# A change to a kernel

A Trainium2 kernel in raw Bass. Each change is traced through the code before it is run; then its result is given, and at the end why.

## The inputs

The reference program's inputs, by name, type and shape:

~~~text
x: float32 [4, 512, 512]
fside_BxS2xS2_0: float32 [4, 512, 512]
ctx_1024: float32 [4, 512, 256]
L0_attn_in_proj_weight: float32 [2048, 512]
L0_attn_conv1d_weight: float32 [1024, 1, 4]
L0_attn_x_proj_weight: float32 [160, 1024]
L0_attn_dt_proj_weight: float32 [1024, 128]
L0_attn_dt_proj_bias: float32 [1024]
L0_attn_A_log: float32 [1024, 16]
L0_attn_D: float32 [1024]
L0_attn_out_proj_weight: float32 [512, 1024]
L0_ffn_gate_w: float32 [16, 512]
L0_ffn_w1: float32 [16, 128, 512]
L0_ffn_w2: float32 [16, 512, 128]
L0_ffn_w3: float32 [16, 128, 512]
L0_ffn_ws_gate: float32 [512, 512]
L0_ffn_ws_up: float32 [512, 512]
L0_ffn_ws_down: float32 [512, 512]
L0_ffn_shared_gate_w: float32 [1, 512]
~~~

## The kernel

This version passes the check below. Parts that the changes do not touch are left out, as marked.

~~~python
from contextlib import ExitStack
import numpy as np
import concourse.bass as bass
from concourse import mybir
F32 = mybir.dt.float32
BF16 = mybir.dt.bfloat16
U32 = mybir.dt.uint32
ALU = mybir.AluOpType
ACT = mybir.ActivationFunctionType
AX = mybir.AxisListType
P = 128
B = 4
T = 512
D = 512
DI = 1024
NS = 16
DTR = 128
TAPS = 4
INT = 256
NE = 16
NSH = 4
TT = T // P
KD = D // P
NBLK = DI // P
UNITS = NBLK * NS
PAIRS = UNITS // 2
# ... lines 27 to 63 left out
TAIL = 8
LOGITS_AT = 2
ROUTE_AT = 5
ROUTE_EXP_AT = 6
ROUTE_PROB_AT = 8
RANK_AT = 14
# ... lines 70 to 85 stand in the diff
        def sb(name, shape, dt=F32):
            return ctx.enter_context(nc.sbuf_tensor(name, shape, dt))
        def sem(name):
            return ctx.enter_context(nc.semaphore(name))
        bc_dram = nc.dram_tensor("bc_dram", (2 * NS, T), F32, kind="Internal").ap()
        xs_dram = nc.dram_tensor("xs_dram", (ROUTED * P, D), F32, kind="Internal").ap()
# ... lines 92 to 102 left out
        dtb = sb("dtb", [P, NBLK])
# ... lines 104 to 110 left out
        x2 = sb("x2", [P, TT, D])
        x3T = sb("x3T", [P, KD, T])
        delta = sb("delta", [P, NBLK, T])
        u = sb("u", [P, NBLK, T])
        zg = sb("zg", [P, NBLK, T])
        BB = sb("BB", [P, NS, T])
        CB = sb("CB", [P, NS, T])
        du = sb("du", [P, 2, T])
# ... lines 119 to 121 left out
        xn = sb("xn", [P, TT, D])
        xT = sb("xT", [P, KD, T])
        hm = sb("hm", [P, 2, T])
        st = sb("st", [P, TT, 6])
        mv = sb("mv", [P, TT, 2])
        rstd = sb("rstd", [P, TT])
# ... lines 128 to 131 left out
        tw = sb("tw", [P, 2, TT])
# ... lines 133 to 140 left out
        guw = CB[:, 0:4, :]
        zb = BB[:, 4:8, :].rearrange("p a b -> p (a b)").bitcast(BF16)
        q_rows = [zb[:, 0:2048], zb[:, 2048:4096]]
        zb = CB[:, 4:8, :].rearrange("p a b -> p (a b)").bitcast(BF16)
        q_cols = [zb[:, 0:2048], zb[:, 2048:4096]]
        x1n = BB[:, 8:12, :]
        dnw = CB[:, 8:10, :].rearrange("p a (b i) -> p (a b) i", b=2)
        dnwT = CB[:, 10:12, :]
        hth = BB[:, 12:14, :].rearrange("p a (b i) -> p (a b) i", b=2)
# ... lines 150 to 155 stand in the diff
        xs = hm
        xsT = [xT[:, i, :].rearrange("p (k t) -> p k t", k=KD) for i in range(2)]
        ys = [xT[:, 2 + i, :] for i in range(2)]
        back = [[ew_up.rearrange("p s d -> p (s d)")[:, t * D:(t + 1) * D] for t in range(TT)],
# ... lines 160 to 174 left out
        sp_e = [pairs[:, i, :] for i in range(4)]
        sp_w = [late_pairs[:, i, :] for i in range(4)]
        sp_ln = [work[:, 4096 + i * T:4096 + (i + 1) * T] for i in range(4)]
        bank = [ctx.enter_context(nc.psum_tensor(f"bank{i}", [P, 512], F32)) for i in range(8)]
        acc = bank[0:4]
# ... lines 180 to 183 left out
        def rows_bank(r):
            return bank[1] if r < 2 else bank[0]
        def width(v):
            return TH if v < SHARED else P
        R = bank[4:7]
        Y = bank[7]
        S = {n: sem(n) for n in (
# ... lines 191 to 197 stand in the diff
            "x_res o_used xw_in var_ready rstd_ready xn_ready tr_done xc_ps s_arg s_pow diag_ready sbc_ps "
            "rinv_ready wdiag_ready mg_ready wsc_ps wsc_ready q_ready qT_ps qT_ready lin_ps h_ready hth_ready "
            "a_ready x3_ready lg_ps ex_arg ex_ready "
            "linkA linkAN linkLN linkX linkG linkO linkS").split()}
# ... lines 202 to 207 left out
        def wait(eng, name, value):
            if value > 0:
                eng.wait_ge(S[name], value)
        class Chain:
            def __init__(self, eng, name, base):
                self.eng, self.sem, self.base, self.n = eng, S[name], base, 0
            def mark(self, ins):
                self.n += 1
                ins.then_inc(self.sem, 1)
            def wait(self):
                self.eng.wait_ge(self.sem, self.base + self.n)
            def __call__(self, ins):
                self.mark(ins)
                self.wait()
# ... lines 222 to 225 left out
        def _(sp):
            def batch_x(b):
                return x[b].rearrange("(t p) d -> p t d", p=P)
            def load_x(b):
                if b >= 2:
                    sp.wait_ge(S["scattered"], 16 * 2 * TT * (b - 1))
                else:
                    wait(sp, "a_tr_done", TT * b)
                sp.dma_start(xn[:], batch_x(b)).then_inc(S["x_in"], 16)
            def weight(kind, b, i):
# ... lines 236 to 239 left out
                src = {"xi": w_in[i], "z": w_in[i + NBLK], "o": out_w[i]}[kind]
                sp.dma_start(wst[:, n % W_RING, :], src).then_inc(w_in_s[n % W_RING], 16)
# ... lines 242 to 244 left out
            def load_res(b):
                sp.wait_ge(S["dbu_ready"], PAIRS * b + PAIRS - 2)
                sp.dma_start(x1n, batch_x(b)).then_inc(S["x_res"], 16)
# ... lines 248 to 272 left out
            def load_up(be, w):
# ... lines 274 to 278 left out
                sp.dma_start(ew_up[:, n % UP_RING, :], expert(be, w)[:, 0:2 * D]).then_inc(up_in[n % UP_RING], 16)
            def load_down(be, w):
# ... lines 281 to 283 left out
                else:
                    wait(sp, "mix_done", 2 * TT * be)
                sp.dma_start(ew_dn[:, n % DOWN_RING, :], expert(be, w)[:, 2 * D:3 * D]
                             ).then_inc(down_in[n % DOWN_RING], 16)
            def load_rows(be, r):
# ... lines 289 to 291 left out
                elif be > 0:
                    sp.wait_ge(S["mix_done"], 2 * TT * be)
                sp.dma_start(xs[:, n % 2, :], xs_dram[r * P:(r + 1) * P, :]).then_inc(xs_in[n % 2], 16)
            def store_rows(be, r):
                n = ROUTED * be + r
                sp.wait_ge(S["y_ready"], n + 1)
                if r == 0:
                    wait(sp, "ys_back", 16 * 2 * TT * be)
                sp.dma_start(ys_dram[r * P:(r + 1) * P, :], ys[n % 2]).then_inc(ys_out[n % 2], 16)
            def load_first_experts(be):
                for w in range(UP_RING):
                    load_up(be, w)
                for w in range(DOWN_RING):
                    load_down(be, w)
            def load_experts(be):
# ... lines 307 to 312 left out
                sp.wait_ge(S["dl_ps"], NBLK * min(be + 2, B))
# ... lines 314 to 326 left out
            for dst, src in ((cw, conv_w), (dtb, dt_b), (dsk, d_skip), (A_sb, a_log), (xpw, xp_w),
                             (dtw, dt_w), (gatew, gate_w)):
                sp.dma_start(dst[:], src).then_inc(S["const_in"], 16)
# ... lines 330 to 336 stand in the diff
                bc_rows(b)
                wait(sp, "q_ready", 4 * TT * (b - 1) + 2 * TT)
                broadcast(b, 0)
                weights("z", b, 4, NBLK)
                wait(sp, "lin_ps", 2 * TT * b)
                broadcast(b, 1)
                weights("o", b, 0, 4)
                wait(sp, "linkO", 3 * TT * b)
# ... lines 345 to 350 stand in the diff
                    sp.wait_ge(S["zeros"], 1)
                    for r in range(ROUTED):
                        sp.dma_start(xs_dram[r * P:(r + 1) * P, :], x3T[:, 0, :]).then_inc(S["xs_zeroed"], 16)
                weights("o", b, 4, NBLK - 1)
                load_gate_up(b)
                if b + 1 < B:
# ... lines 357 to 364 left out
            sp.wait_ge(S["out_done"], 16 * B)
        @block.gpsimd
        def _(pool):
# ... lines 368 to 383 left out
            def power(ready, value, dst, src, exponent, done):
                pool.wait_ge(S[ready], value)
                nc.gpsimd.tensor_tensor(dst, src, exponent, ALU.pow).then_inc(S[done], 1)
            def head(a):
                power("a_var_ready", a + 1, rstd[:], mv[:, :, 1], halfpow[:, 1, :], "a_rstd_ready")
            def norm(l):
                power("var_ready", l + 1, rstd[:], mv[:, :, 1], halfpow[:, 1, :], "rstd_ready")
# ... lines 391 to 413 stand in the diff
                    pool.wait_ge(S["u_ready"], NBLK * b + j + 1)
                    wait(pool, "dbu_ready", PAIRS * b + NS // 2 * (j - 1))
                    nc.gpsimd.tensor_tensor(du[:, j % 2, :], delta[:, j, :], u[:, j, :], ALU.mult
                                            ).then_inc(S["du_ready"], 1)
                def chunk(k):
                    j, n0 = k // (NS // 2), 2 * (k % (NS // 2))
                    pool.wait_ge(S["du_ready"], NBLK * b + j + 1)
# ... lines 421 to 427 stand in the diff
                def pair(m):
                    lo, hi = prod[2 * (m % PAIR_SLOTS)], prod[2 * (m % PAIR_SLOTS) + 1]
                    pool.wait_ge(S["prod_done"], UNITS * b + 2 * m + 2)
                    nc.gpsimd.tensor_tensor(lo, lo, hi, ALU.add).then_inc(S["pair_ready"], 1)
                def scatter(i, t):
                    be = b - 1
                    if i == 0 and t == 0:
                        pool.wait_ge(S["route_done"], 2 * (be + 1))
                        pool.wait_ge(S["xn_ready"], TT * 2 * (be + 1))
# ... lines 437 to 441 left out
                    nc.gpsimd.indirect_dma_start(xs_dram[:, :], bass.IndirectOffsetOnAxis(ap=posi[:, i, t:t + 1], axis=0),
                                                 xn[:, t, :], None).then_inc(S["scattered"], 16)
                def gather(i, t):
# ... lines 445 to 451 left out
                    nc.gpsimd.indirect_dma_start(back[1 - i][t], None, ys_dram[:, :],
                                                 bass.IndirectOffsetOnAxis(ap=posi[:, i, t:t + 1], axis=0)
                                                 ).then_inc(S["ys_back"], 16)
                for k in range(PAIRS + TAIL):
                    if scan and k < PAIRS:
                        if k == 0:
                            du_block(0)
# ... lines 459 to 464 stand in the diff
                        for i in range(2):
                            for t in range(TT):
                                if k == SCATTER_AT + i:
                                    scatter(i, t)
                                if k == GATHER_AT + i:
# ... lines 470 to 479 left out
        def _(sc):
            def head(a, t):
                sc.wait_ge(S["a_tr_done"], TT * a + t + 1)
                if a > 1 and t == 0:
                    sc.wait_ge(S["gu_done"], VISITS * (a - 1))
                    for s in range(2):
                        sc.wait_ge(ys_out[s], 16 * ring_uses(a - 1, s))
                nc.scalar.copy(xT[:, :, t * P:(t + 1) * P],
                               bank[4 + t % 2][:, :].rearrange("p (k t) -> p k t", k=KD)).then_inc(S["xT_ready"], 1)
            def head_apply(a, t):
                sc.wait_ge(S["x_in"], 16 * (a + 1))
                sc.wait_ge(S["a_shift_ready"], a + 1)
                nc.scalar.activation(xn[:, t, :], xn[:, t, :], ACT.Identity, scale=rstd[:, t:t + 1],
                                     bias=shift[:, t:t + 1]).then_inc(S["a_xn_ready"], 1)
            def xi(a, m):
                ps = bank[6 + m % 2]
                sc.wait_ge(S["xi_ps"], NBLK * a + m + 1)
                if m < 2:
                    wait(sc, "down_done", VISITS * (a - 1))
                else:
                    sc.wait_ge(S["conv_done"], NBLK * a + m - 1)
                wait(sc, "y_done", NBLK * (a - 1) + m + 1)
# ... lines 502 to 504 left out
            def silu_x(a, m):
                sc.wait_ge(S["conv_done"], NBLK * a + m + 1)
                nc.scalar.activation(u[:, m, :], u[:, m, :], ACT.Silu).then_inc(S["u_ready"], 1)
            def z(a, m):
                sc.wait_ge(S["z_ps"], NBLK * a + m + 1)
                nc.scalar.activation(zg[:, m, :], bank[6 + m % 2][:, :], ACT.Silu).then_inc(S["z_ready"], 1)
            def bc_dt(a):
                sc.wait_ge(S["bc_ps"], a + 1)
                nc.scalar.copy(bcS, bank[4][0:2 * NS, :]).then_inc(S["bc_ready"], 1)
                sc.wait_ge(S["dt_ps"], a + 1)
                wait(sc, "mix_done", 2 * TT * (a - 1))
                nc.scalar.copy(dtT, bank[5][:, :]).then_inc(S["dt_ready"], 1)
            def softplus(a, group):
                ms = range(4 * group, 4 * group + 4)
# ... lines 519 to 535 stand in the diff
                             ew_up.rearrange("p s d -> p (s d)").rearrange("p (t d) -> p t d", t=TT)
                             ).then_inc(S["out_done"], 16)
            def scan_stage(b, scan, experts):
                def decay(c):
                    j, n, q = c // NS, c % NS, UNITS * b + c
                    if n == 0:
                        sc.wait_ge(S["delta_ready"], NBLK * b + j + 1)
                    wait(sc, "prod_done", q - RING + 1)
                    nc.scalar.activation(R[q % RING][:, :], delta[:, j, :], ACT.Exp, scale=A_sb[:, j, n:n + 1]
                                         ).then_inc(S["da_ready"], 1)
                def x3(i):
                    if i == 0:
                        sc.wait_ge(S["tr_done"], 2 * b)
                    nc.scalar.copy(x3T[:, i, :], acc[i][:, :]).then_inc(S["x3_ready"], 1)
                def router():
                    sc.wait_ge(S["ex_arg"], b)
                    nc.scalar.activation(pr[:, 0, :, :], pr[:, 0, :, :], ACT.Exp)
                    nc.scalar.activation(gm[:, 3, :], lg[:, :, NE], ACT.Exp, scale=-1.0).then_inc(S["ex_ready"], 1)
                def rows(r):
                    n = ROUTED * (b - 1) + r
                    sc.wait_ge(S["rows_ps"], n + 1)
                    if r >= 2:
                        sc.wait_ge(S["gu_done"], VISITS * (b - 1) + SHARED + r - 1)
                    nc.scalar.copy(xT[:, n % 2, :], rows_bank(r)[:, :]).then_inc(S["rows_ready"], 1)
                def tanh_g(v):
                    q, n = VISITS * (b - 1) + v, width(v)
                    sc.wait_ge(S["gu_done"], q + 1)
                    wait(sc, "t1_done", q - 1)
                    nc.scalar.activation(th[:, v % 2, 0:n], gu_bank(v)[:, 0:n], ACT.Tanh, scale=0.5
                                         ).then_inc(S["eth_ready"], 1)
                def y_rows(r):
                    n = ROUTED * (b - 1) + r
                    sc.wait_ge(S["down_done"], VISITS * (b - 1) + SHARED + r + 1)
                    if r >= 2:
                        sc.wait_ge(ys_out[n % 2], 16 * (ring_uses(b - 1, n % 2) + r // 2))
                    else:
                        sc.wait_ge(S["route_done"], 2 * b)
                    nc.scalar.copy(ys[n % 2], down_ps[1][:, :]).then_inc(S["y_ready"], 1)
                if scan:
                    sc.wait_ge(S["z_ready"], NBLK * (b + 1))
                    decay(0)
                    decay(1)
                for p in range(UNITS + TAIL):
# ... lines 579 to 593 left out
                                y_rows(r)
                    if scan and b + 1 < B:
# ... lines 596 to 601 stand in the diff
                for t in range(TT):
                    i = TT * side + t
                    nc.scalar.activation(src[:, t, :], src[:, t, :], ACT.Identity, scale=rr[:, 2, i:i + 1],
                                         bias=magic[:, 0:1]).then_inc(S["mg_ready"], 1)
            def weight_scales(m, layer):
                sc.wait_ge(S["wsc_ps"], 2 * m + layer + 1)
                nc.scalar.copy(wsc, acc[2][:, :]).then_inc(S["wsc_ready"], 1)
            def gates(m):
                for t in range(TT):
                    sc.wait_ge(S["h_ready"], TT * m + t + 1)
                    nc.scalar.activation(hth[:, t, :], x1n[:, t, 0:INT], ACT.Silu).then_inc(S["hth_ready"], 1)
            def phase1(a, m):
                if a is not None:
# ... lines 615 to 618 left out
                    if a == 0:
                        sc.wait_ge(S["const_in"], 16 * 7)
                        nc.scalar.activation(A_sb[:], A_sb[:], ACT.Exp).then_inc(S["a_exp"], 1)
# ... lines 622 to 625 left out
                    silu_x(a, 1)
                    for i in range(3, NBLK - 1):
# ... lines 628 to 634 stand in the diff
                if a is not None:
                    silu_x(a, NBLK - 2)
                    silu_x(a, NBLK - 1)
                    bc_dt(a)
                if m is not None:
                    gates(m)
                if a is not None:
                    softplus(a, 0)
# ... lines 643 to 648 stand in the diff
                if a is not None:
                    softplus(a, 1)
                    for i in range(3, NBLK):
                        z(a, i)
# ... lines 653 to 660 stand in the diff
        @block.vector
        def _(ve):
# ... lines 663 to 665 left out
            def norm_stats(l, src, st, mv, var_ready, link):
                for t in range(TT):
                    link.mark(V.bn_stats(st[:, t, :], src[:, t, :]))
                link.wait()
                carrier()
                for t in range(TT):
                    link.mark(V.bn_aggr(mv[:, t, :], st[:, t, :]))
                link.wait()
                V.tensor_scalar(mv[:, :, 1], mv[:, :, 1], EPS_LN, None, ALU.add).then_inc(S[var_ready], 1)
                assert link.n == LINKS["LN"], ("LN", link.n)
            def norm_apply(l, src, dst, mv, rstd, var_ready, rstd_ready, xn_ready):
                ve.wait_ge(S[rstd_ready], l + 1)
                ve.wait_ge(S[var_ready], l + 1)
                for t in range(TT):
                    V.tensor_scalar(dst[:, t, :], src[:, t, :], mv[:, t, 0:1], rstd[:, t:t + 1],
                                    ALU.subtract, ALU.mult).then_inc(S[xn_ready], 1)
# ... lines 682 to 684 left out
            def head_shift(a):
                ve.wait_ge(S["a_rstd_ready"], a + 1)
                ve.wait_ge(S["a_var_ready"], a + 1)
                V.scalar_tensor_tensor(out=shift[:], in0=mv[:, :, 0], scalar=-1.0, in1=rstd[:],
                                       op0=ALU.mult, op1=ALU.mult).then_inc(S["a_shift_ready"], 1)
            linkA = [Chain(ve, "linkA", LINKS["A"] * a) for a in range(B)]
            def conv(a, m):
                link, xp = linkA[a], etm[:, m % 2, :]
                if m == 0:
                    link(V.memset(etm[:, :, 0:TAPS - 1], 0.0))
                ve.wait_ge(S["xpad_ready"], NBLK * a + m + 1)
                for j in range(TAPS - 1):
                    ins = V.scalar_tensor_tensor(out=u[:, m, :], in0=xp[:, j:j + T], scalar=cw[:, m, j:j + 1],
                                                 in1=u[:, m, :], op0=ALU.mult, op1=ALU.add)
# ... lines 699 to 726 stand in the diff
                    ve.wait_ge(S["da_ready"], q + 1)
                    ve.wait_ge(S["dbu_ready"], PAIRS * b + c // 2 + 1)
                    V.tensor_tensor_scan(R[q % RING][:, :], R[q % RING][:, :], dBu[:, c // 2 % CHUNK_SLOTS, c % 2, :],
                                         0.0, ALU.mult, ALU.add).then_inc(S["scan_done"], 1)
                def product(c):
                    n, q = c % NS, UNITS * b + c
# ... lines 733 to 738 stand in the diff
                    ve.wait_ge(S["nsum_done"], PAIRS * b + NS // 2 * (j + 1))
                    V.scalar_tensor_tensor(out=Y[:, :], in0=u[:, j, :], scalar=dsk[:, j:j + 1], in1=Y[:, :],
                                           op0=ALU.mult, op1=ALU.add).then_inc(S["linkS"], 1)
                    ve.wait_ge(S["linkS"], NBLK * b + j + 1)
                    V.tensor_tensor(zg[:, j, :], Y[:, :], zg[:, j, :], ALU.mult).then_inc(S["y_done"], 1)
                def expert_gate(v):
                    q, n = VISITS * (b - 1) + v, width(v)
                    ve.wait_ge(S["eth_ready"], q + 1)
                    wait(ve, "down_done", q - 1)
# ... lines 748 to 750 left out
                def expert_up(v):
                    q, n = VISITS * (b - 1) + v, width(v)
                    ve.wait_ge(S["t1_done"], q + 1)
                    V.tensor_tensor(eT[:, v % 2, 0:n], eT[:, v % 2, 0:n], gu_bank(v)[:, n:2 * n], ALU.mult
                                    ).then_inc(S["t2_done"], 1)
                def finish_shared(half):
                    ve.wait_ge(S["down_done"], VISITS * (b - 1) + NSH * (half + 1))
                    for i in range(TT // 2):
# ... lines 759 to 776 stand in the diff
                        scan_unit(p)
                    if scan and 1 <= p <= UNITS:
                        product(p - 1)
                    if scan and p >= NS + Y_BEHIND and p % NS == Y_BEHIND:
                        gated(p // NS - 1)
                    if experts:
# ... lines 783 to 794 left out
                                expert_up(v)
                        for half in range(2):
# ... lines 797 to 804 stand in the diff
                        if p == NORM_AT:
# ... lines 806 to 811 stand in the diff
                    self.x, self.w, self.wT = ((x1n, guw, guwT), (act, dnw, dnwT))[layer]
                    self.width = (D, INT)[layer]
                    self.kt = self.width // P
                    self.inv = (2, 7)[layer]
                def link(self, first):
                    done = COLUMN_LINKS + (sum(QUANT_LINKS[0]) if self.layer else 0) + sum(QUANT_LINKS[self.layer][:first])
                    return Chain(ve, "linkX", (COLUMN_LINKS + sum(map(sum, QUANT_LINKS))) * self.b + done)
                def reduce(self):
# ... lines 820 to 827 left out
                    link.wait()
# ... lines 829 to 832 left out
                def diag(self):
                    kt, link = self.kt, self.link(1)
                    ve.wait_ge(S["s_pow"], self.r + 1)
                    link(V.tensor_scalar(col[:, 5, 0:kt], col[:, 4, 0:kt], EPS_Q, None, ALU.max))
                    link(V.reciprocal(col[:, 6, 0:kt], col[:, 5, 0:kt]))
                    for d0, row in ((4, 6), (0, 5)):
                        for k in range(kt):
                            V.tensor_scalar(dg[:, d0 + k, :], ident[:], col[:, row, k:k + 1], None, ALU.mult
                                            ).then_inc(S["diag_ready"], 1)
                    assert link.n == QUANT_LINKS[self.layer][1], ("diag", link.n)
                def scales(self):
                    link = self.link(2)
# ... lines 845 to 853 stand in the diff
                        link.wait()
                        link(V.tensor_scalar(rr[:, 1, r0:r0 + TT], rr[:, 0, r0:r0 + TT], EPS_Q, 1.0 / QMAX,
                                             ALU.max, ALU.mult))
                        V.reciprocal(rr[:, 2, r0:r0 + TT], rr[:, 1, r0:r0 + TT]).then_inc(S["rinv_ready"], 1)
                    for t in range(TT):
                        V.tensor_scalar(dg[:, t, :], ident[:], rr[:, 1, TT + t:TT + t + 1], None, ALU.mult
                                        ).then_inc(S["wdiag_ready"], 1)
                    assert link.n == QUANT_LINKS[self.layer][2], ("scales", link.n)
                def integers(self):
                    for i in range(2 * TT):
                        ve.wait_ge(S["mg_ready"], 2 * TT * self.r + i + 1)
                        src, o = (self.x if i < TT else self.w)[:, i % TT, :], (i % TT) * self.width
                        V.tensor_scalar(q_rows[i // TT][:, o:o + self.width], src, MAGIC, QMAX,
                                        ALU.subtract, ALU.min).then_inc(S["q_ready"], 1)
# ... lines 868 to 874 left out
                def scaled(self, t, ready):
                    ve.wait_ge(S["lin_ps"], TT * self.r + t + 1)
                    V.scalar_tensor_tensor(out=x1n[:, t, :], in0=acc[t][:, :], scalar=rr[:, 1, t:t + 1], in1=wsc,
                                           op0=ALU.mult, op1=ALU.mult).then_inc(S[ready], 1)
# ... lines 879 to 887 stand in the diff
                for wT, row, kt in ((guwT, 1, KD), (dnwT, 8, 2)):
                    for k in range(kt):
                        link.mark(V.tensor_reduce(col[:, row, k:k + 1], wT[:, k, :], AX.X, ALU.max,
                                                  apply_absolute_value=True))
                link.wait()
                link.mark(V.tensor_scalar(col[:, 1, 0:KD], col[:, 1, 0:KD], EPS_Q, None, ALU.max))
# ... lines 894 to 897 left out
            def gated_rows(m):
                for t in range(TT):
                    ve.wait_ge(S["hth_ready"], TT * m + t + 1)
                    V.tensor_tensor(act[:, t, :], hth[:, t, :], x1n[:, t, INT:D], ALU.mult).then_inc(S["a_ready"], 1)
            def second_residual(m, q):
                link_o = 3 * TT * m
                for t in range(TT):
# ... lines 905 to 918 stand in the diff
                    residual(m)
                    ve.wait_ge(S["linkO"], 3 * TT * m + TT)
                    row_stats(m, 2 * m)
                if a is not None:
                    conv(a, 0)
                if m is not None:
# ... lines 925 to 935 stand in the diff
                if m is not None:
                    q0.diag()
                if a is not None:
# ... lines 939 to 944 stand in the diff
                    q0.integers()
                if a is not None:
                    conv(a, 7)
                if m is not None:
                    q0.transposed()
                    ve.wait_ge(S["wsc_ready"], q0.r + 1)
# ... lines 951 to 986 stand in the diff
                        softplus(a, i)
                    assert linkA[a].n == LINKS["A"], ("A", linkA[a].n)
# ... lines 989 to 996 left out
            def choice(b, link, step):
                link.wait()
# ... lines 999 to 1020 left out
                else:
# ... lines 1022 to 1027 left out
                    link.wait()
                    V.tensor_tensor(pr[:, 0, :, :], pr[:, 1, :, :], pr[:, 2, :, :], ALU.add
                                    ).then_inc(S["route_ready"], 1)
            def places(b, link, step):
                rank, count = ranks[:, 0, :, :], ranks[:, 1, :, :]
                link.wait()
# ... lines 1034 to 1081 left out
        def _(pe):
# ... lines 1083 to 1090 left out
            def head(a, t):
                pe.wait_ge(S["a_xn_ready"], TT * a + t + 1)
                if t < 2:
                    wait(pe, "prod_done", UNITS * a)
                else:
                    pe.wait_ge(S["xT_ready"], TT * a + t - 1)
                for k in range(KD):
                    ins = nc.tensor.transpose(bank[4 + t % 2][:, k * P:(k + 1) * P], xn[:, t, k * P:(k + 1) * P],
                                              ident[:])
                ins.then_inc(S["a_tr_done"], 1)
# ... lines 1101 to 1235 left out
            def diag_rows(m, layer):
                kt = (KD, 2)[layer]
                for side, (dst, d0) in enumerate(((acc[1], 4), (acc[0], 0))):
                    pe.wait_ge(S["diag_ready"], 2 * (KD + 2) * m + (2 * KD if layer else 0) + kt * (side + 1))
                    for i in range(kt):
                        ins = mm(dst[:, i * P:(i + 1) * P], ones[:], dg[:, d0 + i, :], start=True, stop=True)
                    ins.then_inc(S["sbc_ps"], 1)
            def scale_rows(m, layer):
                pe.wait_ge(S["wdiag_ready"], TT * (2 * m + layer + 1))
# ... lines 1245 to 1247 left out
            def integers(m, layer):
                r, kt = 2 * m + layer, (KD, 2)[layer]
                width = kt * P
# ... lines 1251 to 1275 left out
            def mixer_out(m, k):
                if k == 0:
                    wait(pe, "y_ready", ROUTED * m)
                    wait(pe, "rows_ready", ROUTED * m)
                    wait(pe, "t2_done", VISITS * m)
                pe.wait_ge(S["y_done"], NBLK * m + k + 1)
                slot = weights_in("o", m, k)
                for t in range(TT):
                    ins = mm(acc[t][:, :], zg[:, k, t * P:(t + 1) * P], wst[:, slot, :],
                             start=(k == 0), stop=(k == NBLK - 1))
# ... lines 1286 to 1297 stand in the diff
                        pe.wait_ge(S["const_in"], 16 * 7)
                    bc_dt(a, 0)
                if m is not None:
                    norm_transposes(2 * m, x1n, acc, "xn_ready", "tr_done")
# ... lines 1302 to 1404 left out
~~~

## The check

Each version is built for the chip and then run in the instruction-level simulator with its race detector on. The run must end, and the outputs must be finite and agree with the reference within bounds. A version can fail by a data race, a semaphore race, a deadlock, NaN or inf, wrong values, a read of memory that it has not written, or a refusal by the build. The simulator fills memory that was never written with NaN and refuses most reads of bytes that still belong to an earlier tile.

## Change 1, to the kernel above

~~~diff
--- before.py
+++ after.py
@@ -70,16 +70,16 @@
 RANK_VISIT = 3
 ROUTE_POS_AT = 16
 SCATTER_AT = 11
-GATHER_AT = 59
-COMBINE_AT = 130
+GATHER_AT = PAIRS + TAIL - 2
+COMBINE_AT = UNITS + TAIL - 2
 STATS_AT = 60
 NORM_AT = 66
 OUT_AT = 113
 def nsum_at(m):
     return 2 * m + (7 if m % (NS // 2) == 0 else 5)
-LINKS = {"A": 1 + 2 * NBLK + 2 * NBLK, "LN": 8, "G": 40}
+LINKS = {"A": 1 + 2 * NBLK, "LN": 8, "G": 40}
 COLUMN_LINKS = 10
-QUANT_LINKS = ((4 + 1, 2, 18), (2 + 1, 2, 18))
+QUANT_LINKS = ((4 + 1, 2, 14), (2 + 1, 2, 14))
 def build(nc, x, w_in, conv_w, xp_w, dt_w, dt_b, a_log, d_skip, out_w, gu_w, gu_wT, dn_w, dn_wT, gate_w,
           exp_w, out):
     with ExitStack() as ctx:
@@ -150,6 +150,7 @@
         act = BB[:, 14:16, :].rearrange("p a (b i) -> p (a b) i", b=2)
         dg = CB[:, 12:14, :].rearrange("p a (b c) -> p (a b) c", b=4)
         wsc = CB[:, 14, :]
+        wrow = CB[:, 15, :]
         etf = etm.rearrange("p s t -> p (s t)")
         th = etf[:, 0:T].rearrange("p (s t) -> p s t", s=2)
         eT = etf[:, T:2 * T].rearrange("p (s t) -> p s t", s=2)
@@ -191,7 +192,8 @@
             "const_in zero_done ident_done const_done a_exp init "
             "x_in a_var_ready a_rstd_ready a_xn_ready a_tr_done xT_ready "
             "xi_ps xpad_ready conv_done u_ready z_ps z_ready bc_ps bc_ready bc_out dt_ps dt_ready dl_ps "
-            "sp_abs sp_exp relu_ready sp_w_ready sp_ln_ready sp_err_ready delta_less delta_ready a_shift_ready "
+            "sp_abs sp_exp relu_ready sp_w_ready sp_ln_ready sp_inv_ready sp_lost sp_err_ready sum_ready delta_ready "
+            "a_shift_ready w_row w_scaled "
             "du_ready dbu_ready da_ready scan_done prod_done pair_ready nsum_done y_done "
             "rows_ps rows_ready gu_done eth_ready t1_done t2_done down_done shared_done y_ready "
             "mix_done out_done zeros xs_zeroed scattered ys_back route_ready rank_ps rank_copied route_done "
@@ -330,7 +332,6 @@
             for b in range(B):
                 if b > 0:
                     weights("xi", b, 3, NBLK)
-                    load_first_experts(b - 1)
                 else:
                     weights("xi", b, W_RING, NBLK)
                 weights("z", b, 0, 4)
@@ -345,6 +346,7 @@
                 broadcast(b, 2)
                 broadcast(b, 3)
                 if b > 0:
+                    load_first_experts(b - 1)
                     load_experts(b - 1)
                 else:
                     load_x(1)
@@ -391,23 +393,38 @@
             def smooth(m, layer):
                 kt = (KD, 2)[layer]
                 power("s_arg", 2 * m + layer + 1, col[:, 4, 0:kt], col[:, 3, 0:kt], halfpow[:, 0, 0:kt], "s_pow")
-            def softplus(a, m):
+            def softplus_sum(a, m):
+                pool.wait_ge(S["sp_ln_ready"], NBLK * a + m + 1)
+                nc.gpsimd.tensor_tensor(delta[:, m, :], delta[:, m, :], sp_ln[m % 4], ALU.add
+                                        ).then_inc(S["sum_ready"], 1)
+            def softplus_less(a, m):
+                pool.wait_ge(S["sum_ready"], NBLK * a + m + 1)
                 pool.wait_ge(S["sp_err_ready"], NBLK * a + m + 1)
-                nc.gpsimd.tensor_tensor(delta[:, m, :], delta[:, m, :], sp_e[m % 4], ALU.subtract
-                                        ).then_inc(S["delta_less"], 1)
+                nc.gpsimd.tensor_tensor(delta[:, m, :], delta[:, m, :], sp_w[m % 4], ALU.subtract
+                                        ).then_inc(S["delta_ready"], 1)
+            def scale_weights(m, layer):
+                src, n = ((guw, D), (dnw, INT))[layer]
+                pool.wait_ge(S["w_row"], 2 * m + layer + 1)
+                for t in range(TT):
+                    nc.gpsimd.tensor_tensor(src[:, t, :], src[:, t, :], wrow[:, 0:n], ALU.mult
+                                            ).then_inc(S["w_scaled"], 1)
             def phase1(a, m):
                 if m is not None:
                     norm(2 * m)
                     smooth(m, 0)
+                    scale_weights(m, 0)
                     smooth(m, 1)
-                if a is not None:
-                    for i in range(NBLK // 2):
-                        softplus(a, i)
+                    scale_weights(m, 1)
+                if a is not None:
+                    for i in range(4):
+                        softplus_sum(a, i)
+                    for i in range(4):
+                        softplus_less(a, i)
                 if m is not None:
                     norm(2 * m + 1)
                 if a is not None:
-                    for i in range(NBLK // 2, NBLK):
-                        softplus(a, i)
+                    for i in range(4, 8):
+                        softplus_sum(a, i)
             def scan_stage(b, scan, experts):
                 def du_block(j):
                     pool.wait_ge(S["delta_ready"], NBLK * b + j + 1)
@@ -421,7 +438,7 @@
                     pool.wait_ge(bcast[n0 // 4], 32 * (b + 1))
                     wait(pool, "scan_done", UNITS * b + 2 * (k - CHUNK_SLOTS + 1))
                     if k == 2:
-                        pool.wait_ge(S["delta_ready"], NBLK * (b + 1))
+                        pool.wait_ge(S["sum_ready"], NBLK * (b + 1))
                     nc.gpsimd.tensor_tensor(
                         dBu[:, k % CHUNK_SLOTS, :, :], du[:, j % 2:j % 2 + 1, :].broadcast_to([P, 2, T]),
                         BB[:, n0:n0 + 2, :], ALU.mult).then_inc(S["dbu_ready"], 1)
@@ -459,6 +476,9 @@
                         if k % (NS // 2) == 5 and k // (NS // 2) + 1 < NBLK:
                             du_block(k // (NS // 2) + 1)
                         chunk(k)
+                        if k == 1:
+                            for i in range(4, 8):
+                                softplus_less(b, i)
                     if scan and 0 <= k - PAIR_BEHIND < PAIRS:
                         pair(k - PAIR_BEHIND)
                     if experts:
@@ -519,17 +539,24 @@
                 for m in ms:
                     sc.wait_ge(S["dl_ps"], NBLK * a + m + 1)
                     if m >= 4:
-                        sc.wait_ge(S["delta_less"], NBLK * a + m - 3)
+                        sc.wait_ge(S["sp_err_ready"], NBLK * a + m - 3)
                     nc.scalar.activation(sp_e[m % 4], bank[4 + m % 2][:, :], ACT.Abs, bias=dtb[:, m:m + 1]
                                          ).then_inc(S["sp_abs"], 1)
+                    nc.scalar.activation(delta[:, m, :], bank[4 + m % 2][:, :], ACT.Relu, bias=dtb[:, m:m + 1]
+                                         ).then_inc(S["relu_ready"], 1)
                 for m in ms:
                     sc.wait_ge(S["sp_abs"], NBLK * a + m + 1)
                     nc.scalar.activation(sp_e[m % 4], sp_e[m % 4], ACT.Exp, scale=-1.0).then_inc(S["sp_exp"], 1)
                 for m in ms:
                     sc.wait_ge(S["sp_w_ready"], NBLK * a + m + 1)
                     if m >= 4:
-                        sc.wait_ge(S["delta_ready"], NBLK * a + m - 3)
+                        sc.wait_ge(S["sum_ready"], NBLK * a + m - 3)
                     nc.scalar.activation(sp_ln[m % 4], sp_w[m % 4], ACT.Ln).then_inc(S["sp_ln_ready"], 1)
+                for m in ms:
+                    sc.wait_ge(S["sp_ln_ready"], NBLK * a + m + 1)
+                    sc.wait_ge(S["sp_lost"], NBLK * a + m + 1)
+                    nc.scalar.activation(sp_w[m % 4], sp_ln[m % 4], ACT.Exp, scale=-1.0
+                                         ).then_inc(S["sp_inv_ready"], 1)
             def store(be):
                 sc.wait_ge(S["mix_done"], 2 * TT * (be + 1))
                 sc.dma_start(out[be].rearrange("(t p) d -> p t d", p=P),
@@ -596,6 +623,10 @@
                         for t in range(TT):
                             if p == NORM_AT + 2 + 2 * t:
                                 head_apply(b + 1, t)
+            def weight_row(m, layer):
+                n = (D, INT)[layer]
+                sc.wait_ge(S["sbc_ps"], 2 * (2 * m + layer) + 2)
+                nc.scalar.copy(wrow[:, 0:n], acc[0][:, 0:n]).then_inc(S["w_row"], 1)
             def magic_rows(m, layer, side):
                 src = ((x1n, guw), (act, dnw))[layer][side]
                 sc.wait_ge(S["rinv_ready"], 2 * (2 * m + layer) + side + 1)
@@ -628,7 +659,10 @@
                         xi(a, i)
                         silu_x(a, i - 1)
                     xi(a, NBLK - 1)
-                if m is not None:
+                if m is not None and m > 0:
+                    store(m - 1)
+                if m is not None:
+                    weight_row(m, 0)
                     magic_rows(m, 0, 0)
                     magic_rows(m, 0, 1)
                     weight_scales(m, 0)
@@ -643,6 +677,7 @@
                     for i in range(3):
                         z(a, i)
                 if m is not None:
+                    weight_row(m, 1)
                     magic_rows(m, 1, 0)
                     magic_rows(m, 1, 1)
                     weight_scales(m, 1)
@@ -653,8 +688,6 @@
             for b in range(B):
                 phase1(b, b - 1 if b > 0 else None)
                 scan_stage(b, True, b > 0)
-                if b > 0:
-                    store(b - 1)
             phase1(None, B - 1)
             scan_stage(B, False, True)
             store(B - 1)
@@ -699,28 +732,21 @@
                     if j < TAPS - 2:
                         link(ins)
                 ins.then_inc(S["conv_done"], 1)
-            def relu(a, m):
-                ve.wait_ge(S["sp_abs"], NBLK * a + m + 1)
-                V.tensor_scalar(delta[:, m, :], bank[4 + m % 2][:, :], dtb[:, m:m + 1], 0.0, ALU.add, ALU.max
-                                ).then_inc(S["relu_ready"], 1)
             def one_more(a, m):
                 ve.wait_ge(S["sp_exp"], NBLK * a + m + 1)
                 if m >= 4:
-                    ve.wait_ge(S["sp_ln_ready"], NBLK * a + m - 3)
+                    ve.wait_ge(S["delta_ready"], NBLK * a + m - 3)
                 V.tensor_scalar(sp_w[m % 4], sp_e[m % 4], 1.0, None, ALU.add).then_inc(S["sp_w_ready"], 1)
             def lost(a, m):
-                link, i = linkA[a], m % 4
+                i = m % 4
                 ve.wait_ge(S["sp_w_ready"], NBLK * a + m + 1)
-                link(V.scalar_tensor_tensor(out=sp_e[i], in0=sp_w[i], scalar=1.0, in1=sp_e[i],
-                                            op0=ALU.subtract, op1=ALU.subtract))
-                if m > 0:
-                    ve.wait_ge(S["sp_err_ready"], NBLK * a + m)
-                link(V.reciprocal(du[:, 1, :], sp_w[i]))
-                V.tensor_tensor(sp_e[i], sp_e[i], du[:, 1, :], ALU.mult).then_inc(S["sp_err_ready"], 1)
+                V.scalar_tensor_tensor(out=sp_e[i], in0=sp_w[i], scalar=1.0, in1=sp_e[i],
+                                       op0=ALU.subtract, op1=ALU.subtract).then_inc(S["sp_lost"], 1)
             def softplus(a, m):
-                ve.wait_ge(S["sp_ln_ready"], NBLK * a + m + 1)
-                ve.wait_ge(S["delta_less"], NBLK * a + m + 1)
-                V.tensor_tensor(delta[:, m, :], delta[:, m, :], sp_ln[m % 4], ALU.add).then_inc(S["delta_ready"], 1)
+                i = m % 4
+                ve.wait_ge(S["sp_lost"], NBLK * a + m + 1)
+                ve.wait_ge(S["sp_inv_ready"], NBLK * a + m + 1)
+                V.tensor_tensor(sp_w[i], sp_e[i], sp_w[i], ALU.mult).then_inc(S["sp_err_ready"], 1)
             def scan_stage(b, scan, experts):
                 def scan_unit(c):
                     q = UNITS * b + c
@@ -733,6 +759,8 @@
                     ve.wait_ge(S["scan_done"], q + 1)
                     ve.wait_ge(bcast[n // 4], 32 * (b + 1))
                     wait(ve, "nsum_done", PAIRS * b + c // 2 - PAIR_SLOTS + 1)
+                    if 4 <= c < 8:
+                        ve.wait_ge(S["delta_ready"], NBLK * b + c + 1)
                     V.tensor_tensor(prod[c % (2 * PAIR_SLOTS)], R[q % RING][:, :], CB[:, n, :], ALU.mult
                                     ).then_inc(S["prod_done"], 1)
                 def gated(j):
@@ -759,18 +787,6 @@
                         t = half * TT // 2 + i
                         V.scalar_tensor_tensor(out=x2[:, t, :], in0=down_ps[i][:, :], scalar=sg[:, t:t + 1],
                                                in1=x2[:, t, :], op0=ALU.mult, op1=ALU.add).then_inc(S["shared_done"], 1)
-                def combine(i):
-                    be = b - 1
-                    if i == 0:
-                        ve.wait_ge(S["ys_back"], 16 * 2 * TT * (be + 1))
-                    for t in range(TT):
-                        if i == 0:
-                            ve.wait_ge(S["shared_done"], TT * be + t + 1)
-                        else:
-                            ve.wait_ge(S["mix_done"], 2 * TT * be + t + 1)
-                        V.scalar_tensor_tensor(out=back[1 - i][t], in0=back[1 - i][t], scalar=tw[:, i, t:t + 1],
-                                               in1=x2[:, t, :] if i == 0 else back[1][t],
-                                               op0=ALU.mult, op1=ALU.add).then_inc(S["mix_done"], 1)
                 link = Chain(ve, "linkG", LINKS["G"] * (b - 1)) if experts else None
                 for p in range(UNITS + TAIL):
                     if scan and p < UNITS:
@@ -797,8 +813,8 @@
                             if VISIT_AT[NSH * (half + 1) - 1] + FINISH_BEHIND == p:
                                 finish_shared(half)
                         for i in range(2):
-                            if p == COMBINE_AT + i:
-                                combine(i)
+                            if not scan and p == COMBINE_AT + i:
+                                combine(b - 1, i)
                     if scan and b + 1 < B:
                         if p == STATS_AT:
                             head_stats(b + 1)
@@ -806,6 +822,17 @@
                             head_shift(b + 1)
                 if experts:
                     assert link.n == LINKS["G"], ("G", link.n)
+            def combine(be, i):
+                if i == 0:
+                    ve.wait_ge(S["ys_back"], 16 * 2 * TT * (be + 1))
+                for t in range(TT):
+                    if i == 0:
+                        ve.wait_ge(S["shared_done"], TT * be + t + 1)
+                    else:
+                        ve.wait_ge(S["mix_done"], 2 * TT * be + t + 1)
+                    V.scalar_tensor_tensor(out=back[1 - i][t], in0=back[1 - i][t], scalar=tw[:, i, t:t + 1],
+                                           in1=x2[:, t, :] if i == 0 else back[1][t],
+                                           op0=ALU.mult, op1=ALU.add).then_inc(S["mix_done"], 1)
             class Quant:
                 def __init__(self, b, layer):
                     self.b, self.layer, self.r = b, layer, 2 * b + layer
@@ -845,9 +872,12 @@
                     for side, (src, row) in enumerate(((self.x, acc[1]), (self.w, acc[0]))):
                         r0 = TT * side
                         ve.wait_ge(S["sbc_ps"], 2 * self.r + side + 1)
-                        for t in range(TT):
-                            link.mark(V.tensor_tensor(src[:, t, :], src[:, t, :], row[:, 0:self.width], ALU.mult))
-                        link.wait()
+                        if side == 0:
+                            for t in range(TT):
+                                link.mark(V.tensor_tensor(src[:, t, :], src[:, t, :], row[:, 0:self.width], ALU.mult))
+                            link.wait()
+                        else:
+                            ve.wait_ge(S["w_scaled"], TT * (self.r + 1))
                         for t in range(TT):
                             link.mark(V.tensor_reduce(rr[:, 0, r0 + t:r0 + t + 1], src[:, t, :], AX.X, ALU.max,
                                                       apply_absolute_value=True))
@@ -879,9 +909,9 @@
             def residual(b):
                 ve.wait_ge(S["o_used"], NBLK * (b + 1))
                 ve.wait_ge(S["x_res"], 16 * (b + 1))
-                wait(ve, "mix_done", 2 * TT * b)
+                ve.wait_ge(S["a_tr_done"], TT * min(b + 2, B))
                 for t in range(TT):
-                    V.tensor_tensor(x2[:, t, :], x1n[:, t, :], acc[t][:, :], ALU.add).then_inc(S["linkO"], 1)
+                    V.tensor_tensor(xn[:, t, :], x1n[:, t, :], acc[t][:, :], ALU.add).then_inc(S["linkO"], 1)
             def weight_columns(m):
                 link = Chain(ve, "linkX", (COLUMN_LINKS + sum(map(sum, QUANT_LINKS))) * m)
                 ve.wait_ge(S["xw_in"], 64 * (m + 1))
@@ -905,14 +935,12 @@
                     q.scaled(t, "linkO")
                 for t in range(TT):
                     ve.wait_ge(S["linkO"], link_o + TT + t + 1)
-                    V.tensor_tensor(x2[:, t, :], x2[:, t, :], x1n[:, t, :], ALU.add).then_inc(S["linkO"], 1)
+                    V.tensor_tensor(x2[:, t, :], xn[:, t, :], x1n[:, t, :], ALU.add).then_inc(S["linkO"], 1)
                 ve.wait_ge(S["linkO"], link_o + 3 * TT)
             def row_stats(m, l):
-                norm_stats(l, x2, st, mv, "var_ready", Chain(ve, "linkLN", LINKS["LN"] * l))
+                norm_stats(l, x2 if l % 2 else xn, st, mv, "var_ready", Chain(ve, "linkLN", LINKS["LN"] * l))
             def rows_norm(m, l):
-                if l % 2 == 1:
-                    ve.wait_ge(S["a_tr_done"], TT * min(l // 2 + 2, B))
-                norm_apply(l, x2, xn if l % 2 else x1n, mv, rstd, "var_ready", "rstd_ready", "xn_ready")
+                norm_apply(l, x2 if l % 2 else xn, xn if l % 2 else x1n, mv, rstd, "var_ready", "rstd_ready", "xn_ready")
             def phase1(a, m):
                 if m is not None:
                     q0, q1 = Quant(m, 0), Quant(m, 1)
@@ -925,11 +953,11 @@
                     rows_norm(m, 2 * m)
                 if a is not None:
                     conv(a, 1)
-                    conv(a, 2)
                 if m is not None:
                     weight_columns(m)
                     q0.reduce()
                 if a is not None:
+                    conv(a, 2)
                     conv(a, 3)
                 if a is not None:
                     conv(a, 4)
@@ -939,6 +967,9 @@
                     conv(a, 5)
                 if m is not None:
                     q0.scales()
+                    if m > 0:
+                        combine(m - 1, 0)
+                        combine(m - 1, 1)
                 if a is not None:
                     conv(a, 6)
                 if m is not None:
@@ -951,36 +982,34 @@
                     for t in range(TT):
                         q0.scaled(t, "h_ready")
                     gated_rows(m)
-                if a is not None:
-                    for i in range(4):
-                        relu(a, i)
                 if m is not None:
                     q1.reduce()
-                    q1.diag()
-                    q1.scales()
                 if a is not None:
                     for i in range(4):
                         one_more(a, i)
+                if m is not None:
+                    q1.diag()
+                if a is not None:
                     for i in range(4):
                         lost(a, i)
                 if m is not None:
+                    q1.scales()
                     q1.integers()
                 if a is not None:
                     for i in range(4):
                         softplus(a, i)
                 if m is not None:
                     q1.transposed()
-                if a is not None:
-                    for i in range(4, 8):
-                        relu(a, i)
                 if m is not None:
                     ve.wait_ge(S["wsc_ready"], q1.r + 1)
                     second_residual(m, q1)
                     row_stats(m, 2 * m + 1)
-                    rows_norm(m, 2 * m + 1)
                 if a is not None:
                     for i in range(4, 8):
                         one_more(a, i)
+                if m is not None:
+                    rows_norm(m, 2 * m + 1)
+                if a is not None:
                     for i in range(4, 8):
                         lost(a, i)
                     for i in range(4, 8):
@@ -1286,12 +1315,14 @@
                 ins.then_inc(S["o_used"], 1)
             def phase1(a, m):
                 if a is not None:
-                    for t in range(TT):
-                        head(a, t)
+                    head(a, 0)
+                    head(a, 1)
+                if m is not None:
+                    mixer_out(m, NBLK - 1)
+                if a is not None:
+                    head(a, 2)
+                    head(a, 3)
                     xi(a, 0)
-                if m is not None:
-                    mixer_out(m, NBLK - 1)
-                if a is not None:
                     xi(a, 1)
                     xi(a, 2)
                     if m is None:
~~~

### Trace

1. Hunks in order.
- Constants: GATHER_AT = 64+8-2 = 70, COMBINE_AT = 128+8-2 = 134; LINKS["A"] = 17; scales links 14.
- `wrow = CB[:, 15, :]` is new.
- Semaphores: `delta_less` is gone; `sp_inv_ready sp_lost sum_ready w_row w_scaled` are new.
- SP: `load_first_experts(b - 1)` moves behind `broadcast(b, 3)`.
- Pool: `softplus` becomes `softplus_sum` and `softplus_less`; `scale_weights` is new; chunk 2 waits on `sum_ready`; four `softplus_less` calls run at k == 1.
- ScalarE: Relu goes into `delta`, a second Exp into `sp_w`; `weight_row` is new; `store(m - 1)` moves into phase1.
- VectorE: `relu` is removed; `lost` and `softplus` are reworked; `product` gains a wait; `combine` moves into phase1; scales drops the weight multiply; the residual goes to `xn`; phase1 is reordered.
- PE: `mixer_out(m, NBLK - 1)` moves between head 1 and head 2.

2. Constants. conv makes one memset link plus links at j = 0 and 1 for 8 blocks: 1+16 = 17, as LINKS says. In scales, side 0 marks 4 multiplies, 4 reduces and 1 link (9); side 1 marks 4 reduces and 1 link (5). The sum is 14 and the assert holds. Pool's loop runs k = 0..71, so 70 and 71 are reached; VectorE's runs p = 0..135, so 134 and 135 are reached.

3. `wrow`. CB row 15 is next to `wsc` (row 14), and `dg` covers rows 12 and 13, so the printed views do not overlap it. `weight_row` writes it before `w_row` is incremented, and Pool reads it after `w_row` reaches 2m+layer+1. Layer 1 overwrites it: ScalarE waits for `sbc_ps` of layer 1, which follows q1.diag, which follows q0.scales with its `w_scaled` wait. The layer-0 reads are over by then. Pool's operands `guw`, `dnw` and `wrow` are all SBUF, so the Trainium skill's PSUM page, which denies GpSimd any PSUM operand, is respected: ScalarE does the PSUM read of `acc[0]`.

4. Softplus at a = 1, m = 0. ScalarE writes Abs to `sp_e` and Relu to `delta`; Exp gives `sp_e`; VectorE `one_more` writes `sp_w`; ScalarE Ln reads `sp_w`; VectorE `lost` writes `sp_e`. ScalarE's Exp into `sp_w` waits for `sp_ln_ready` and `sp_lost`, so both readers of `sp_w` are done. VectorE multiplies after `sp_inv_ready`, and Pool subtracts after `sum_ready` and `sp_err_ready`. For m = 4 the Abs waits on `sp_err_ready` 8a+1 and `one_more` on `delta_ready` 8a+1, covering the slot. Relu's completion is ahead of `softplus_sum` through the waits behind it: Exp waits on `sp_abs` only, but Ln is later on the same in-order ScalarE queue. Whether the detector credits that queue order as completion is not stated; this stays a small open point.

5. Does phase1(1, 0) finish? VectorE's `q0.scales` waits `w_scaled >= 4`; Pool's `scale_weights(0, 0)` waits `w_row >= 1`; ScalarE has no store at m = 0 and reaches `weight_row(0, 0)` after its xi work, waiting `sbc_ps >= 2`, which q0.diag feeds. conv 3 to 5 precede scales, while ScalarE's xi(7) wants `conv_done` of 8a+6, that is conv(5), which is before scales. This works. For layer 1, ScalarE's softplus group 0 needs `sp_lost` of block 3, and `lost` stands before `q1.scales`; then `weight_row(0, 1)` follows. No cycle appears there.

6. The moved residual. `residual(0)` waits `a_tr_done >= 8`, which needs PE's head(1, 0..3), with `mixer_out(0, 7)` between. Head t = 2 waits `xT_ready` from ScalarE's head copies, which do not wait on the residual. `xn` is overwritten only after the transposes that read it. It closes on the line `ve.wait_ge(S["a_tr_done"], TT * min(b + 2, B))`.

7. Now m = 1, phase1(2, 1). Where does output of batch 0 get combined? In scan_stage(1, True, True) the line `if not scan and p == COMBINE_AT + i` is false, so `mix_done` stays at 0 from that call. VectorE reaches it only here: `q0.scales()`, then `if m > 0: combine(m - 1, 0); combine(m - 1, 1)`.

8. What does ScalarE do meanwhile? Its phase1 has `if m is not None and m > 0: store(m - 1)` and only afterwards `weight_row(m, 0)`. store(0) begins `sc.wait_ge(S["mix_done"], 2 * TT * (be + 1))`, i.e. `mix_done >= 8`. The wait is on ScalarE's own stream, so everything behind it is held, `weight_row(1, 0)` included.

9. Can `q0.scales` end without `weight_row(1, 0)`? Side 0 needs `sbc_ps >= 5`, which PE gives from q0.diag. Side 1 executes `ve.wait_ge(S["w_scaled"], TT * (self.r + 1))` with r = 2, so 12. The increments so far are 8: four each for (0, 0) and (0, 1). The next four come from Pool's `scale_weights(1, 0)`, which begins `pool.wait_ge(S["w_row"], 2 * m + layer + 1)`, i.e. 3. `w_row` stands at 2 and its third increment is the copy in `weight_row(1, 0)`.

10. The ring is closed: VectorE in q0.scales waits for Pool; Pool waits for `w_row` 3; ScalarE stands in store(0) waiting for `mix_done` 8; the eight increments are in combine(0, 0) and combine(0, 1), behind q0.scales on VectorE. Is there another source of `mix_done`? The only printed increment is in `combine`, whose printed calls are these and the `not scan` one of the last stage, which comes later. Each of the three engine streams is in order, so no schedule escapes.

11. Remaining places. `load_first_experts` after broadcast 3 loads into `ew_up`, which `back` aliases; its waiting lines (274 to 278) are left out. Pool's chunk 2 now waits only for `sum_ready`, while its `softplus_less` at k == 1 still reads `sp_w`; the layout of `work` and of `dBu` is left out, so an overlap cannot be judged. The wait in `product` for 4 <= c < 8 guards the `prod` side. `du_block(j)` still waits on `delta_ready`.

12. Weighing. Possible races (Relu against the Pool sum, the chunk-2 wait) are unproven, and the second depends on unseen lines. The ring of steps 8 to 10 is certain on every schedule, met at the first phase1 with m = 1. The forecast is that the run halts there, with ScalarE, Pool and VectorE each waiting for another.

Verdict before the run: it deadlocks (chance of passing: 3 in 100).

### Result

The version deadlocked.

~~~text
DeadlockException: Deadlock detected!
simulate(): machine quiescent with 62 timeline(s) still parked — deadlock:
  core 0 I-1149: parked on SemWait { wait: SyncWait { sync_type: semaphore, id: 119, ant_name: Some("bc_ready"), wait_mode: sem_ge_imm, wait_value: Some(3), wait_reg: None }, receive_overhead_ns: 0 }
  core 0 I-11742: parked on SemWait { wait: SyncWait { sync_type: semaphore, id: 136, ant_name: Some("w_scaled"), wait_mode: sem_ge_imm, wait_value: Some(12), wait_reg: None }, receive_overhead_ns: 7 }
  core 0 I-16818: parked on SemWait { wait: SyncWait { sync_type: semaphore, id: 177, ant_name: Some("wdiag_ready"), wait_mode: sem_ge_imm, wait_value: Some(12), wait_reg: None }, receive_overhead_ns: 29 }
[cut]
~~~

## Trying a fix

Steps 8 to 10 of the trace found this fault. I-11742, parked on w_scaled at 12, is the side-1 wait of q0.scales for r = 2; the wdiag_ready 12 and bc_ready 3 waits stand downstream. ScalarE must issue weight_row(1, 0) before store(0), whose mix_done wait needs combine.

~~~diff
--- before.py
+++ after.py
@@ -660,10 +660,10 @@
                         silu_x(a, i - 1)
                     xi(a, NBLK - 1)
-                if m is not None and m > 0:
-                    store(m - 1)
                 if m is not None:
                     weight_row(m, 0)
                     magic_rows(m, 0, 0)
                     magic_rows(m, 0, 1)
+                    if m > 0:
+                        store(m - 1)
                     weight_scales(m, 0)
                 if a is not None:
~~~

weight_row(1, 0) now raises w_row to 3, Pool supplies w_scaled 12, and q0.scales ends. Both rinv_ready increments precede combine, so the magic rows cannot hold the store in a new ring. The store still precedes bc_dt and the last stage. The remaining risk is a race or wait hidden by the deadlock, such as the storage behind back[1] or the left-out waits of load_up; these likely follow linkO, so a pass is more likely. Chance of passing: 80 in 100.

The patched version passed the check.

The pass confirms that the ring is gone and that no second fault was hidden behind it in the check; the patched version was not run on a chip. The patch cures the fault and keeps `store` and `combine` in phase1. It gives up only the store's place ahead of the layer-0 weight row and magic rows. Directly behind `weight_row(m, 0)` would also break the ring. The forecast's word on `load_up` guessed at left-out lines.

## Why change 1 failed

The deciding rule comes from the code: an engine's stream stops at an unmet `wait_ge`, so an instruction behind it cannot supply what another engine needs to release it. Before the change, `combine` ran inside the scan stage, ahead of the store that follows that stage on ScalarE, so the wait held nothing that `combine` needed.

A chip would hang too (not run): the Trainium skill's page on debugging hangs names unsatisfiable semaphore waits as a cause.

The trace in hindsight. The forecast before the first run was right; steps 7 to 10 decided it and hold. Step 11 left doubts resting on omitted lines: the moved `load_first_experts`, and chunk 2 waiting for `sum_ready` in place of `delta_ready`. Its word "only" is false as written: the printed `chunk` also waits for `du_ready` and `bcast`, and chunk 2 stands behind the four `softplus_less` calls in Pool's stream. Step 4 left open whether queue order alone covers the Relu write. The patched version keeps all of these places unchanged and passes with the race detector on, which settles them for the check; for a chip they stay not run.

To carry over. When a producer or a wait moves in an engine's stream, list each wait on the producer's semaphore and check that no engine holds, behind such a wait, an increment that the producer's own engine needs first, directly or through other engines.
